# A change to a kernel

A Trainium2 kernel in raw Bass. Each change is traced through the code before it is run; then its result is given, and at the end why.

## The inputs

The reference program's inputs, by name, type and shape:

~~~text
L0_attn_x: float32 [2, 1024, 128]
L0_attn_time_mix_k: float32 [1, 1, 128]
L0_attn_time_mix_v: float32 [1, 1, 128]
L0_attn_time_mix_r: float32 [1, 1, 128]
L0_attn_time_decay: float32 [128]
L0_attn_time_first: float32 [128]
L0_attn_Wk: float32 [128, 128]
L0_attn_Wv: float32 [128, 128]
L0_attn_Wr: float32 [128, 128]
L0_attn_Wo: float32 [128, 128]
L0_ffn_Ws: float32 [128, 8]
L0_ffn_bs: float32 [8]
L0_ffn_Wg: float32 [8, 128, 344]
L0_ffn_Wu: float32 [8, 128, 344]
L0_ffn_Wd: float32 [8, 344, 128]
L1_attn_Wq: float32 [128, 128]
L1_attn_Wk: float32 [128, 128]
L1_attn_Wv: float32 [128, 128]
L1_attn_Wg: float32 [128, 128]
L1_attn_Wo: float32 [128, 128]
L1_attn_gn_w: float32 [128]
L1_attn_gn_b: float32 [128]
L1_ffn_rw1: float32 [128, 128]
L1_ffn_rb1: float32 [128]
L1_ffn_rw2: float32 [128, 8]
L1_ffn_rb2: float32 [8]
L1_ffn_we1: float32 [8, 128, 512]
L1_ffn_be1: float32 [8, 512]
L1_ffn_we2: float32 [8, 512, 128]
L1_ffn_be2: float32 [8, 128]
~~~

## The kernel

This version passes the check below. Parts that the changes do not touch are left out, as marked.

~~~python
from contextlib import ExitStack
import numpy as np
import concourse.bass as bass
# ... lines 4 to 9 stand in the diff
AX = mybir.AxisListType
P = 128
NB, S = 2, 1024
NT = S // P
HALF = 512
NH = S // HALF
HT = HALF // P
E, K = 8, 2
F0, F1 = 344, 512
CH = [-(-F0 // P), -(-F1 // P)]
WD = [2 * F0, F1]
UP = [F0 + CH[0] * P, F1]
WIDE = [WD[k] + CH[k] * P for k in range(2)]
KIND = {0: 0, 2: 0, 3: 1, 5: 1}
CALL = {0: 0, 2: 1, 3: 0, 5: 1}
SUB = {0: 0, 2: 1, 3: 2, 5: 3}
GRP = 4
TILES = K * S // P + E - 1
NG = -(-TILES // GRP)
NSB = GRP * NG
NPAIR = -(-TILES // 2)
PASSES = [(0, 0), (0, 1), (2, 0), (2, 1), (3, 0), (3, 1), (5, 0), (5, 1)]
DRAINED = (1, 3, 5, 7)
H, DH = 16, 8
NCH = S // P
VW = 5 * 32
# ... lines 36 to 44 left out
K_SEG = K_TIE + E * E
K_ONE = K_SEG + E * NT
K_J = K_ONE + E
# ... lines 48 to 50 left out
K_PART = K_QUAD + 4
NCONST = K_PART + 3
B_TRI, B_ONE, B_SEL = 0, P, 2 * P
# ... lines 54 to 56 left out
NBIAS = F1 + P
PITCH = [2.15, 2.25]
LENGTH = [TILES * p for p in PITCH]
EXP, ROOT, ROUTED, MIXED, ADDED = {}, {}, {}, {}, {}
def timetable():
    def back(f, b):
        ADDED[f, b] = EXP[f, b] + LENGTH[KIND[f]] + 8
        return ADDED[f, b] + 16.5
    for b in range(NB):
        ROOT[0, b] = 11.2 + 8.3 * b
        ROUTED[0, b] = ROOT[0, b] + 5 + b
    EXP[0, 0], EXP[0, 1] = 46, 46 + LENGTH[0]
    for b in range(NB):
        ROOT[1, b] = back(0, b)
        MIXED[1, b] = ROOT[1, b] + 5
        ROOT[2, b] = MIXED[1, b] + 31
        ROUTED[2, b] = ROOT[2, b] + 5
        EXP[2, b] = max(ROUTED[2, b] + 29, EXP[2, 0] + LENGTH[0] if b else 0)
    for b in range(NB):
        ROOT[3, b] = back(2, b)
        ROUTED[3, b] = ROOT[3, b] + 5
        EXP[3, b] = max(ROUTED[3, b] + 32, EXP[3, 0] + LENGTH[1] if b else EXP[2, 1] + LENGTH[0] + 3)
    for b in range(NB):
        ROOT[4, b] = back(3, b)
# ... lines 81 to 83 left out
        ROOT[5, b] = MIXED[4, 1] + CHUNK * NCH + 13 + 25 * b
        ROUTED[5, b] = ROOT[5, b] + 6
    EXP[5, 0] = ROOT[5, 1] - 1
    EXP[5, 1] = max(EXP[5, 0] + LENGTH[1], ROUTED[5, 1] + 32)
# ... lines 88 to 91 left out
def weave(*programs):
    due = [[next(program), number] for number, program in enumerate(programs)]
    while due:
        soonest = min(due)
        soonest[0] = next(programs[soonest[1]], None)
        if soonest[0] is None:
            due.remove(soonest)
class Steps:
    def __init__(self, sem, names):
        self.sem, self.names = sem, list(names)
    def done(self, rnd, name):
        return rnd * len(self.names) + (self.names.index(name) + 1)
def heads(ap, *sizes):
    if len(sizes) == 2:
        return ap.rearrange("p (a b) -> p a b", a=sizes[0])
    return ap.rearrange("p (a b c) -> p a b c", a=sizes[0], b=sizes[1])
# ... lines 108 to 113 left out
def build_block(nc, x_in, w0_in, w1_in, cols_in, sq_in, gn_in, const_in, bconst_in, bias_in, rope_in, decay_in, out):
    ctx = ExitStack()
    with ctx:
        def sb(name, shape, dt=F32):
# ... lines 118 to 125 stand in the diff
        sq = sb("sq", [P, NSQ])
        const = sb("const", [P, NCONST])
# ... lines 128 to 135 left out
        xn = sb("xn", [P, NB, NT, P])
        xnT = sb("xnT", [P, NB, 1 + S])
        zT = sb("zT", [P, NB, S])
        lg = sb("lg", [P, 2, NT * E])
# ... lines 140 to 145 left out
        gap = sb("gap", [P, 2, NT])
        tiles_i = sb("tiles_i", [P, E], I32)
        tiles = sb("tiles", [P, 3, E])
        slot = sb("slot", [P, NT * E])
        mine = sb("mine", [P, K, NT * E])
        pos = sb("pos", [P, K * NT])
# ... lines 152 to 161 stand in the diff
        ys = sb("ys", [P, 2, GRP, P])
# ... lines 163 to 169 stand in the diff
            cursor = [0]
            def carve(*shape):
                n = int(np.prod(shape))
                part = ap[:, cursor[0]:cursor[0] + n]
                cursor[0] += n
                assert cursor[0] <= ap.shape[1]
                return heads(part, *shape) if len(shape) > 1 else part
# ... lines 177 to 180 left out
        carve = carver(mixer[:, :])
        rw_pp, rw_aa, rw_bb = (carve(1 + S) for _ in range(3))
        rw_ex = carve(NH, 4, HALF)
# ... lines 184 to 196 stand in the diff
            return heads(zT[:, b, :], NCH, P)
        def r_halves(b):
# ... lines 199 to 201 left out
        bank = [ctx.enter_context(nc.psum_tensor(f"bank{i}", [P, HALF], F32)) for i in range(8)]
        xT, ybank = bank[2:4]
        score, o = bank[5:7], bank[4]
        ld_x = [sem(f"ld_x{b}") for b in range(NB)]
        ld_const = sem("ld_const")
        ld_bconst = sem("ld_bconst")
        ld_bias = sem("ld_bias")
# ... lines 209 to 224 stand in the diff
                for b in range(NB)]
        NM_PE = [Steps(sem(f"norm{b}_pe"), [f"tr{i}" for i in range(NH)]) for b in range(NB)]
        NM_ACT = [Steps(sem(f"norm{b}_act"), [f"xn{t}" for t in range(HT, NT)] + [f"xnT{i}" for i in range(NH)])
# ... lines 228 to 239 stand in the diff
        xT_copied = sem("xT_copied")
        w_copied = sem("w_copied")
        up_ready = sem("up_ready")
        gate_ready = sem("gate_ready")
# ... lines 244 to 250 stand in the diff
        RW_EXPS = Steps(sem("rw_exps"), [f"exp{i}" for i in range(NH)])
        RW_PE = Steps(sem("rw_pe"), ["k0", "v0", "r0", "k1", "r1", "v1"])
        RW_INV = Steps(sem("rw_inv"), [f"{s}{i}" for i in range(NH) for s in ("ln", "inv")])
        RW_OUT = Steps(sem("rw_out"), [f"o{i}" for i in range(NH)])
        RW_POOL = Steps(sem("rw_pool"), [f"{s}{i}" for i in range(NH) for s in ("d1", "den")])
        RW_ACT = Steps(sem("rw_act"), [f"th{i}" for i in range(NH)])
        RW_DVE = Steps(sem("rw_dve"), [f"{s}{i}" for i in range(NH) for s in ("pp", "e1b", "e2b", "p", "e1", "e2")]
# ... lines 258 to 260 left out
        RW_ADD = Steps(sem("rw_add"), [f"x{i}" for i in range(NH)])
# ... lines 262 to 268 left out
        RE_ACT = Steps(sem("re_act"), ["v0", "gate0", "v1", "gate1"] + [s.format(0) for s in TURNED] + ["v2", "gate2"]
# ... lines 270 to 272 left out
        RE_DVE = Steps(sem("re_dve"), ["t1_0", "t2_0", "t1_1", "t2_1"]
# ... lines 274 to 277 left out
        RC_PE = Steps(sem("rc_pe"), ["oN", "gT", "o"])
        RC_ACT = Steps(sem("rc_act"), ["oT", "sq", "gT"])
        RC_DVE = Steps(sem("rc_dve"), ["sum", "cen", "var", "eps", "guess"] + NEWTON + ["norm", "gw", "gb", "og", "x"])
        block = ctx.enter_context(nc.Block())
# ... lines 282 to 289 stand in the diff
            return q // NG * TILES + min(GRP * (q % NG + 1), TILES) - 1
# ... lines 291 to 298 stand in the diff
            return x[:, b * NT + i * HT:b * NT + (i + 1) * HT, :]
        def xT_of(b, a=0, n=S):
            return xnT[:, b, 1 + a:1 + a + n]
        @block.sync
        def _(sp):
# ... lines 304 to 332 stand in the diff
                sp.dma_start(bias_raw, bias_in).then_inc(ld_bias, 16)
                yield 62
                load_w(1)
                sp.dma_start(gn[:], gn_in).then_inc(ld_ret, 16)
                sp.dma_start(rope[:, :, :, :], rope_in).then_inc(ld_ret, 16)
                sp.dma_start(decay[:, :], decay_in).then_inc(ld_ret, 16)
            def results():
                for b in range(NB):
                    for t in range(1, NT, 2):
                        yield ADDED[5, b] + 2 * t + 1
                        sp.wait_ge(ADD.sem, ADD.done(PASSES.index((5, b)), f"b{t}"))
                        part = slice(b * NT + t - 1, b * NT + t + 1)
                        sp.dma_start(out[:, part, :], x[:, part, :]).then_inc(st_out, 16)
            sp.dma_start(x[:, 0:NT, :], x_in[:, 0:NT, :]).then_inc(ld_x[0], 16)
# ... lines 347 to 358 stand in the diff
            mm = nc.tensor.matmul
            owners = [pe.alloc_register(f"owner{i}") for i in range(6)]
            ident = const[:, K_ID:K_ID + P]
            held = {}
            def after(steps, rnd, name):
                pe.wait_ge(steps.sem, steps.done(rnd, name))
            def take(i, steps, rnd, name):
                if i in held:
                    pe.wait_ge(*held[i])
                held[i] = steps.sem, steps.done(rnd, name)
                return bank[i]
            def norm(f, b):
                for i in range(NH):
                    yield ROOT[f, b] + 3.2 + .5 * i
                    to = take(5 + i, NM_ACT[b], f, f"xnT{i}")
                    for t in range(i * HT, (i + 1) * HT):
# ... lines 375 to 377 left out
                        last = nc.tensor.transpose(to[:, (t % HT) * P:(t % HT + 1) * P], xn[:, b, t, :], ident)
                    last.then_inc(NM_PE[b].sem, 1)
            def route(f, b):
                k, v, t0 = KIND[f], SUB[f], ROUTED[f, b]
                if k == 1:
                    for i in range(NH):
                        yield t0 + .9 * i
                        after(NM_ACT[b], f, f"xnT{i}")
                        to = take(5 + i, Z_ACT[b], CALL[f], f"z{i}")
                        mm(to[:], sq[:, M_R1:M_R1 + P], xT_of(b, i * HALF, HALF), start=True, stop=True)\
                            .then_inc(Z_PE[b].sem, 1)
                    t0 += 2.5
                yield t0
                own = 6 if (f, b) == (5, 0) else 7
                to = take(own, RT_DVE[b], v, "lg")
                for t in range(NT):
                    if t % HT == 0 and k == 0:
                        after(NM_ACT[b], f, f"xnT{t // HT}")
                    elif t % HT == 0:
                        after(Z_ACT[b], CALL[f], f"z{t // HT}")
                    src = xT_of(b, t * P, P) if k == 0 else zT[:, b, t * P:(t + 1) * P]
                    last = mm(to[:, t * E:(t + 1) * E], src, colv[:, WS + k * E:WS + (k + 1) * E], start=True, stop=True)
                last.then_inc(RT_PE[b].sem, 1)
                yield t0 + 4.6
                to = take(own, RT_DVE[b], v, "slot")
                after(SETUP, 0, "btri")
                after(RT_DVE[b], v, "carry")
                ones, place, total = bconst[:, B_ONE:B_ONE + P], heads(to[:, 64:128], NT, E), to[:, 128:128 + E]
# ... lines 406 to 420 stand in the diff
                k = KIND[PASSES[p][0]]
                n, q, t = p * TILES + j, p * NG + j // GRP, j % GRP
                if t == 0:
                    pe.wait_ge(xT_copied, q + 1)
                pe.wait_ge(w_copied, n + 1)
                e = owner_of(j) if k else None
                rows_in = xT_kept[:, q % 2, t * P:(t + 1) * P]
                for part in range(2 - k):
                    if k == 0 and part == 0 and n:
                        pe.wait_ge(gate_ready, n)
                    elif n:
                        pe.wait_ge(h_done, n)
# ... lines 433 to 439 stand in the diff
                    last.then_inc(up_ready, 1)
            def project_down(p, j):
                k, n = KIND[PASSES[p][0]], p * TILES + j
                if j % 2 == 0 and n:
                    pe.wait_ge(y_copied, p * NPAIR + j // 2)
# ... lines 445 to 447 left out
                for c in range(CH[k]):
                    n_f = min(P, (F0, F1)[k] - c * P)
                    last = mm(y, hT[0:n_f, n % 2, c * P:(c + 1) * P], w_of(k, e, WD[k] + c * P, P, n_f), start=(c == 0),
                              stop=(k == 0 and c == CH[k] - 1))
                if k == 1:
                    last = mm(y, bconst[:, bass.ds(e * P + B_SEL, P)], bparts[:, F1:NBIAS], start=False, stop=True)
# ... lines 454 to 487 left out
            def rwkv(b):
                t0 = MIXED[1, b]
                for name, at, i, j, own, reader in (
                        ("k", 0, 0, 0, 5, (RW_DVE, "e20")), ("v", 1.7, 0, 1, 6, (RW_DVE, "n20")),
                        ("r", 3.4, 0, 2, 7, (RW_ACT, "th0")), ("k", 6.2, 1, 0, 5, (RW_DVE, "e21")),
                        ("r", 7.9, 1, 2, 7, (RW_ACT, "th1")), ("v", 9.6, 1, 1, 7, (RW_DVE, "n21"))):
                    yield t0 + at
                    if at == 0:
                        after(RW_SET, 0, "bb0")
                    after(NM_ACT[b], 1, f"xnT{i}")
                    to = take(own, reader[0], b, reader[1])
                    mm(to[:], rw_w[:, 2 * j, :], xT_of(b, i * HALF, HALF), start=True, stop=False)
                    mm(to[:], rw_w[:, 2 * j + 1, :], xnT[:, b, i * HALF:(i + 1) * HALF], start=False, stop=True)\
                        .then_inc(RW_PE.sem, 1)
                for i in range(NH):
                    yield t0 + 24 + 3 * i
                    after(RW_DVE, b, f"rwkv{i}")
                    to = take(5 + i, RW_ADD, b, f"x{i}")
                    for t in range(HT):
                        last = mm(to[:, t * P:(t + 1) * P], rw_ex[:, i, 0, t * P:(t + 1) * P], sq[:, M_O:M_O + P],
                                  start=True, stop=True)
                    last.then_inc(RW_OUT.sem, 1)
# ... lines 510 to 633 left out
            def retentions():
                for b in range(NB):
                    yield from retention(b)
# ... lines 637 to 643 left out
        def _(act):
            def after(steps, rnd, name):
                act.wait_ge(steps.sem, steps.done(rnd, name))
# ... lines 647 to 651 left out
            def norm(f, b):
                n = sum(g < f for g in KIND)
                for t in range(HT, NT):
                    yield ROOT[f, b] + 2.2 + .3 * (t - HT)
# ... lines 656 to 662 stand in the diff
                    run(xn[:, b, t, :], x[:, b * NT + t, :], ACT.Identity, NM_ACT[b],
                        scale=root[:, b, 1, t:t + 1], bias=root[:, b, 3, t:t + 1])
# ... lines 665 to 668 left out
            def route(f, b):
# ... lines 670 to 677 left out
                after(RT_DVE[b], v, "gap")
# ... lines 679 to 689 stand in the diff
                    act.wait_ge(up_ready, up_made(last_tile(q - 2), 1))
                n = filled(q % NG) * P
                nc.scalar.activation(xT_kept[:, q % 2, 0:n], xT[:, 0:n], ACT.Copy).then_inc(xT_copied, 1)
            def silu(p, j):
                k, n = KIND[PASSES[p][0]], p * TILES + j
                act.wait_ge(up_ready, up_made(n))
# ... lines 696 to 702 left out
            def experts():
                for p, (f, b) in enumerate(PASSES):
                    k, p0 = KIND[f], drained_from(p)
                    t0, pitch = EXP[f, b], PITCH[k]
                    for j in range(TILES):
# ... lines 708 to 721 left out
                        if j % GRP == 2 and (j // GRP + 1 < NG or p not in DRAINED):
                            yield t0 + j * pitch + 1.1
                            copy_x(p * NG + j // GRP + 1)
            def rwkv(b):
# ... lines 726 to 733 stand in the diff
                    ex = rw_ex[:, i, :, :].rearrange("p a b -> p (a b)")
                    run(ex, ex, ACT.Exp, RW_EXPS)
                def inverse(i):
                    after(RW_POOL, b, f"den{i}")
                    after(RW_DVE, b, f"n2{i}")
                    run(rw_ex[:, i, 3, :], rw_ex[:, i, 1, :], ACT.Ln, RW_INV)
                    after(RW_INV, b, f"ln{i}")
                    run(rw_ex[:, i, 3, :], rw_ex[:, i, 3, :], ACT.Exp, RW_INV, scale=-1.0)
                yield t0 + 5
                gate_half(0)
                yield t0 + 6.3
                exponents(0)
                yield t0 + 9.5
                gate_half(1)
                yield t0 + 12
                exponents(1)
                yield t0 + 16.5
                inverse(0)
                yield t0 + 21
                inverse(1)
# ... lines 754 to 792 left out
            def closing(b, i):
# ... lines 794 to 797 left out
                if r:
                    after(RC_PE, r - 1, "oN")
# ... lines 800 to 810 stand in the diff
                yield from route(0, b)
# ... lines 812 to 820 left out
            def retentions():
                for b in range(NB):
                    yield from retention(b)
# ... lines 824 to 829 left out
            weave(experts(), beside(0), beside(1), retentions(), closings(),
# ... lines 831 to 837 stand in the diff
                pool.wait_ge(steps.sem, steps.done(rnd, name))
            def bias_setup():
                def step(ins):
                    ins.then_inc(SETUP.sem, 1)
# ... lines 842 to 849 left out
                last = "btri"
                for i in range(3):
# ... lines 852 to 864 left out
                    last = f"b{i + 1}"
                after(SETUP, 0, last)
            def rwkv_setup():
                def step(ins):
                    ins.then_inc(RW_SET.sem, 1)
                yield 63
                pool.wait_ge(ld_const, 16 * 2)
                pool.wait_ge(ld_sq, 16)
                for j in range(3):
                    step(nc.gpsimd.tensor_scalar(rw_v[:, j:j + 1], colv[:, MIX + j:MIX + j + 1], -1.0, 1.0, ALU.mult, ALU.add))
                after(RW_SET, 0, "omm2")
                for j in range(3):
                    w = sq[:, M_MIX + j * P:M_MIX + (j + 1) * P]
                    step(nc.gpsimd.tensor_scalar(rw_w[:, 2 * j, :], w, colv[:, MIX + j:MIX + j + 1], None, ALU.mult))
                    step(nc.gpsimd.tensor_scalar(rw_w[:, 2 * j + 1, :], w, rw_v[:, j:j + 1], None, ALU.mult))
                after(RW_EXP, 0, "exp")
                step(nc.gpsimd.tensor_scalar(rw_v[:, 4:5], rw_v[:, 3:4], -1.0, None, ALU.mult))
# ... lines 882 to 913 stand in the diff
                    yield MIXED[1, b] + 14.5 + 4.5 * i
                    after(RW_DVE, b, f"bb{i}")
# ... lines 916 to 931 stand in the diff
                        yield MIXED[4, b] - 2 + CHUNK * (c - 1 if c else 0)
                        after(RE_DVE, b, f"t2_{c}")
                        if c >= 2:
                            after(RE_PE, b, f"tr{c - 2}")
                        elif b:
                            after(RE_PE, b - 1, f"tr{NCH - 2 + c}")
                        if c >= 3:
                            after(RE_PE, b, f"kv{c - 3}")
                        elif b:
                            after(RE_PE, b - 1, f"kv{NCH - 2}")
                        qk, qkg = r_qk[:, c % 2, :], r_qkg[:, c % 3, :]
                        nc.gpsimd.tensor_tensor(qk, r_t1, r_t2, ALU.add).then_inc(RE_POOL.sem, 1)
                        after(RE_POOL, b, f"qk{c}")
                        nc.gpsimd.tensor_tensor(qkg[:, 0:P], qk[:, 0:P], const[:, K_GQ:K_GQ + P], ALU.mult)\
# ... lines 946 to 952 stand in the diff
            def after(steps, rnd, name):
                dve.wait_ge(steps.sem, steps.done(rnd, name))
            def rsqrt_guess(steps, r, var, y, tag=""):
                after(steps, r, "eps" + tag)
                V.tensor_scalar(y.bitcast(I32), var.bitcast(I32), -0.5, RSQRT_MAGIC, ALU.mult, ALU.add).then_inc(steps.sem, 1)
            def newton(steps, r, var, y, t, tag=""):
                last = "guess"
                for i in range(3):
# ... lines 961 to 966 left out
                    last = f"newton{i}c"
# ... lines 968 to 977 left out
            def norm_scaled(f, b):
# ... lines 979 to 982 left out
                V.tensor_scalar(var, mv[:, b, :, 1], 1.0, EPS, ALU.mult, ALU.add).then_inc(NORM[b].sem, 1)
                rsqrt_guess(NORM[b], f, var, y)
# ... lines 985 to 991 stand in the diff
                    V.tensor_scalar(xn[:, b, i, :], x[:, b * NT + i, :], mv[:, b, i, 0:1], y[:, i:i + 1],
                                    ALU.subtract, ALU.mult).then_inc(NORM[b].sem, 1)
            def route(f, b):
                k, v, t0 = KIND[f], SUB[f], ROUTED[f, b] + (4.7 if KIND[f] else 2.2)
                R, own = RT_DVE[b], bank[6 if (f, b) == (5, 0) else 7]
                def step(ins):
                    ins.then_inc(R.sem, 1)
# ... lines 999 to 1004 left out
                last = "lg"
# ... lines 1006 to 1028 left out
                after(R, v, "tile127")
                step(V.tensor_scalar(tiles_i[:], tiles_i[:], 7, None, ALU.logical_shift_right))
                after(R, v, "tiles_i")
                step(V.tensor_copy(tiles[:, 0, :], tiles_i[:]))
                after(R, v, "tiles")
# ... lines 1034 to 1039 left out
                after(R, v, "slot")
                step(V.tensor_tensor(mine[:, :, :], pick[:, :, :], slot[:].unsqueeze(1).to_broadcast([P, K, NT * E]), ALU.mult))
# ... lines 1042 to 1062 stand in the diff
            def product(p, j):
                n = p * TILES + j
                dve.wait_ge(gate_ready, n + 1)
                dve.wait_ge(up_ready, up_made(n, 1))
                if n >= 2:
                    dve.wait_ge(down_done, n - 1)
# ... lines 1069 to 1079 stand in the diff
                    t0, pitch = EXP[f, b], PITCH[k]
                    for j in range(TILES):
# ... lines 1082 to 1090 left out
            def add(f, b):
                p = PASSES.index((f, b))
                def one(s, t):
                    row = x[:, b * NT + t, :]
                    V.scalar_tensor_tensor(row, yg[:, s, t, :], cw[:, b, s, t:t + 1], row, ALU.mult, ALU.add)\
                        .then_inc(ADD.sem, 1)
                for t in range(NT + 2):
                    yield ADDED[f, b] + K * t
                    if t == 0:
                        after(RT_DVE[b], SUB[f], "w1")
# ... lines 1101 to 1107 stand in the diff
                        one(1, t - 1)
                    if t >= 2 and f != 5:
# ... lines 1110 to 1209 left out
                def step(ins):
                    ins.then_inc(RE_DVE.sem, 1)
# ... lines 1212 to 1265 left out
                def step(ins):
                    ins.then_inc(RC_DVE.sem, 1)
# ... lines 1268 to 1330 left out
            def retentions():
                for b in range(NB):
                    yield from retention(b)
# ... lines 1334 to 1345 left out
    const = np.zeros((P, NCONST), f32)
# ... lines 1347 to 1361 left out
    for part in range(3):
# ... lines 1363 to 1367 left out
    inv = (1.0 / f32(10000.0) ** (np.arange(0, DH, 2, dtype=f32) / f32(DH))).astype(f32)
# ... lines 1369 to 1383 left out
    w0 = np.concatenate([a["L0_ffn_Wg"], a["L0_ffn_Wu"], down_rows(a["L0_ffn_Wd"], CH[0])], axis=2)
    w1 = np.concatenate([a["L1_ffn_we1"], down_rows(a["L1_ffn_we2"], CH[1])], axis=2)
# ... lines 1386 to 1399 left out
    for part in range(3):
        bias[32 * part:32 * part + E] = np.concatenate([a["L1_ffn_be1"], a["L1_ffn_be2"]], axis=1)
    const, bconst, decay, rope = constants()
# ... lines 1403 to 1411 left out
~~~

## The check

Each version is built for the chip and then run in the instruction-level simulator with its race detector on. The run must end, and the outputs must be finite and agree with the reference within bounds. A version can fail by a data race, a semaphore race, a deadlock, NaN or inf, wrong values, a read of memory that it has not written, or a refusal by the build. The simulator fills memory that was never written with NaN and refuses most reads of bytes that still belong to an earlier tile.

## Change 1, to the kernel above

~~~diff
--- before.py
+++ after.py
@@ -4,6 +4,7 @@
 from concourse import mybir
 F32 = mybir.dt.float32
 BF16 = mybir.dt.bfloat16
+F16 = mybir.dt.float16
 I32 = mybir.dt.int32
 ALU = mybir.AluOpType
 ACT = mybir.ActivationFunctionType
@@ -118,8 +119,8 @@
             return ctx.enter_context(nc.sbuf_tensor(name, shape, dt))
         def sem(name):
             return ctx.enter_context(nc.semaphore(name))
-        xs_dram = [nc.dram_tensor(f"slots_in{b}", [TILES * P, P], F32).ap() for b in range(NB)]
-        ys_dram = [nc.dram_tensor(f"slots_out{b}", [TILES * P, P], F32).ap() for b in range(NB)]
+        xn_dram = [nc.dram_tensor(f"rows_in{b}", [S, P], F32).ap() for b in range(NB)]
+        y_dram = [nc.dram_tensor(f"rows_out{b}", [K * S + P, P], F32).ap() for b in range(NB)]
         x = sb("x", [P, NB * NT, P])
         w_all = [sb(f"w{k}", [P, E * WIDE[k]]) for k in range(2)]
         colv = sb("colv", [P, NCOL])
@@ -152,10 +153,19 @@
         ended = sb("ended", [P, NSB, E])
         owner = sb("owner", [P, NSB])
         cw = sb("cw", [P, NB, K, NT])
-        idx = sb("idx", [P, NB, K * NT], I32)
+        slot_i = sb("slot_i", [P, 2, K * NT], I32)
+        slot_f = sb("slot_f", [P, 2, K * NT])
+        in_tile = sb("in_tile", [P, K * NT, P], F16)
+        of_tile = sb("of_tile", [P, K * NT, NSB], F16)
+        from_row = sb("from_row", [P, K * NT, NSB], F16)
+        unused = sb("unused", [P, NSB])
+        row_i = sb("row_i", [P, NSB], I32)
+        take_from = sb("take_from", [P, NB, NSB], I32)
+        send_to = sb("send_to", [P, NB, NSB], I32)
+        count = sb("count", [P, P + K * NT + 1])
         te = sb("te", [P, NB * NSB], I32)
         xs = sb("xs", [P, 2, GRP, P])
-        w_up = sb("w_up", [P, 3, UP[0]])
+        w_up = sb("w_up", [P, 2, UP[0]])
         xT_kept = sb("xT_kept", [P, 2, GRP * P])
         gate = sb("gate", [P, 2, CH[0] * P])
         hT = sb("hT", [P, 2, CH[1] * P])
@@ -163,7 +173,7 @@
         yg = sb("yg", [P, K, NT, P])
         with nc.sbuf_tensor("mixer", [P, 3 * (1 + S) + NH * 4 * HALF + HALF + 6 * P + 5], F32) as mixer:
             pass
-        kept = sb("kept", [P, 8960])
+        kept = sb("kept", [P, 8456])
         r_v = sb("r_v", [P, 4, 4 * VW])
         decay = sb("decay", [P, H * P])
         def carver(ap):
@@ -184,13 +194,14 @@
         rw_t = carve(HALF)
         rw_w = carve(6, P)
         rw_v = carve(5)
+        count_i = mixer[:, 0:P + K * NT + 1].bitcast(I32)
         carve = carver(kept[:, :])
         r_t1, r_t2 = (carve(2 * P) for _ in range(2))
         r_qk, r_qkg = carve(2, 2 * P), carve(3, 2 * P)
         r_kT, r_qgT, r_qm = carve(2, P), carve(2, P), carve(2, 4, P)
         r_A = carve(2, H * P)
         r_kv, r_S = carve(P), carve(P)
-        r_ogT, r_osq = (carve(HALF) for _ in range(2))
+        r_ogT = r_osq = carve(HALF)
         r_st = carve(3, HT * H)
         r_mean = carve(HT * H)
         def r_gate(b):
@@ -209,16 +220,15 @@
         ld_sq = sem("ld_sq")
         ld_ret = sem("ld_ret")
         ld_w = [sem(f"ld_w{k}") for k in range(2)]
-        ld_xs = [sem(f"ld_xs{i}") for i in range(2)]
+        ld_xs = [[sem(f"ld_xs{i}_{t}") for t in range(GRP)] for i in range(2)]
         st_out = sem("st_out")
-        zero_made = sem("zero_made")
         zero_kept = sem("zero_kept")
-        st_zero = [sem(f"st_zero{b}") for b in range(NB)]
-        scattered = [sem(f"scattered{b}") for b in range(NB)]
-        gathered = [sem(f"gathered{t}") for t in range(NT)]
+        xn_stored = [sem(f"xn_stored{b}") for b in range(NB)]
+        y_back = [sem(f"y_back{i}") for i in range(NT // 2)]
         mixed = sem("mixed")
         v_zero = sem("v_zero")
         NEWTON = [f"newton{i}{s}" for i in range(3) for s in "abc"]
+        COUNT = Steps(sem("counted"), ["c0", "c1", "c2", "f"])
         SETUP = Steps(sem("setup"), ["bconst", "btri", "p1", "r1", "b1", "p2", "r2", "m2", "b2", "p3", "m3", "b3"])
         NORM = [Steps(sem(f"norm{b}_dve"), ["st0"] + [s for t in range(1, NT) for s in (f"st{t}", f"ag{t - 1}")]
                       + [f"ag{NT - 1}", "eps", "guess"] + NEWTON + ["nmr"] + [f"xn{t}" for t in range(HT)])
@@ -228,12 +238,13 @@
                   for b in range(NB)]
         Z_PE = [Steps(sem(f"hidden{b}_pe"), ["z0", "z1"]) for b in range(NB)]
         Z_ACT = [Steps(sem(f"hidden{b}_act"), ["z0", "z1"]) for b in range(NB)]
-        RT_PE = [Steps(sem(f"route{b}_pe"), ["logits", "count"]) for b in range(NB)]
+        RT_PE = [Steps(sem(f"route{b}_pe"), ["logits", "count", "inv"]) for b in range(NB)]
         RT_ACT = [Steps(sem(f"route{b}_act"), ["tanh"]) for b in range(NB)]
         RT_DVE = [Steps(sem(f"route{b}_dve"),
                         ["lg", "top0", "eq0", "nth0", "pick0", "rest", "top1", "eq1", "nth1", "pick1", "sel", "carry",
-                         "gap", "tile127", "tiles_i", "tiles", "end", "start", "slot", "mine", "pos", "idx",
-                         "ended", "owner", "te", "w0", "w1"]) for b in range(NB)]
+                         "gap", "tile127", "tiles_i", "tiles", "end", "start", "slot", "mine", "pos", "slot_i", "tile_i", "in_i",
+                         "tile", "in", "eq", "rows", "in0", "in1",
+                         "ended", "owner", "te", "unused", "row_i", "take", "send", "w0", "w1"]) for b in range(NB)]
         RES = [Steps(sem(f"res{b}"), [f"res{i}" for i in range(NH)]) for b in range(NB)]
         ADD = Steps(sem("add"), ["a0"] + [s for t in range(1, NT) for s in (f"a{t}", f"b{t - 1}")] + [f"b{NT - 1}"])
         xT_ready = sem("xT_ready")
@@ -244,7 +255,7 @@
         h_done = sem("h_done")
         down_done = sem("down_done")
         y_copied = sem("y_copied")
-        st_ys = [sem(f"st_ys{i}") for i in range(2)]
+        y_sent = [sem(f"y_sent{i}") for i in range(4)]
         RW_SET = Steps(sem("rw_set"), [f"omm{i}" for i in range(3)] + [f"w{i}" for i in range(6)]
                        + ["neg", "pp0", "aa0", "bb0"])
         RW_EXP = Steps(sem("rw_exp"), ["exp"])
@@ -282,8 +293,6 @@
         def w_of(k, e, start, n, rows=P):
             view = heads(w_all[k][0:rows, :], E, WIDE[k])[:, bass.ds(e, 1), start:start + n]
             return view.rearrange("p a b -> p (a b)")
-        def rows(slots, g, n=GRP):
-            return slots.rearrange("(j p) d -> p j d", p=P)[:, g * GRP:g * GRP + n, :]
         def filled(g):
             return min(GRP, TILES - g * GRP)
         def last_tile(q):
@@ -291,8 +300,11 @@
         def up_made(n, part=0):
             two = TILES * len([f for f, _ in PASSES if KIND[f] == 0])
             return 2 * n + part + 1 if n < two else two + n + 1
-        def per_token(ap):
-            return ap.unsqueeze(2).to_broadcast([P, HT, P])
+        def xs_landed(q, t):
+            return 16 * len([g for g in range(q % 2, q + 1, 2) if t < filled(g % NG)])
+        def y_sent_by(p, m):
+            return 16 * (p * sum(min(2, TILES - 2 * i) for i in range(m % 4, NPAIR, 4))
+                         + sum(min(2, TILES - 2 * i) for i in range(m % 4, m + 1, 4)))
         def by_tile(ap):
             return ap[:].rearrange("p (e t) -> p t e", t=NT)
         def x_rows(b, i):
@@ -304,29 +316,29 @@
             def load_w(k):
                 for e in range(E):
                     sp.dma_start(w_all[k][:, e * WIDE[k]:(e + 1) * WIDE[k]], (w0_in, w1_in)[k][e]).then_inc(ld_w[k], 16)
-            def zero(b):
-                for g in range(NG):
-                    n = filled(g)
-                    sp.dma_start(rows(xs_dram[b], g, n), heads(zT[:, 1, 0:n * P], n, P)).then_inc(st_zero[b], 16)
-            def loads():
+            def rows_in():
+                for f in KIND:
+                    for b in range(NB):
+                        for i in range(NH):
+                            yield ROOT[f, b] + 3.6 + i
+                            steps, last = (NORM[b], f"xn{HT - 1}") if i == 0 else (NM_ACT[b], f"xn{NT - 1}")
+                            sp.wait_ge(steps.sem, steps.done(f, last))
+                            to = xn_dram[b].rearrange("(t p) d -> p t d", p=P)[:, i * HT:(i + 1) * HT, :]
+                            sp.dma_start(to, xn[:, b, i * HT:(i + 1) * HT, :]).then_inc(xn_stored[b], 16)
+            def rows_back():
                 for p, (f, b) in enumerate(PASSES):
-                    k = KIND[f]
-                    for g in range(NG):
-                        yield EXP[f, b] + max(GRP * (g - 1.5) * PITCH[k], -3.4)
-                        q, n = p * NG + g, filled(g)
-                        if g == 0:
-                            sp.wait_ge(scattered[b], 16 * K * NT * (SUB[f] + 1))
-                        if q >= 2:
-                            sp.wait_ge(xT_ready, q - 1)
-                        sp.dma_start(xs[:, q % 2, 0:n, :], rows(xs_dram[b], g, n)).then_inc(ld_xs[q % 2], 16)
-            def stores():
-                for p, (f, b) in enumerate(PASSES):
-                    k = KIND[f]
-                    for g in range(NG):
-                        yield EXP[f, b] + (GRP * (g + 1) + 2) * PITCH[k]
-                        q, n = p * NG + g, filled(g)
-                        sp.wait_ge(y_copied, p * NPAIR + min(GRP // 2 * (g + 1), NPAIR))
-                        sp.dma_start(rows(ys_dram[b], g, n), ys[:, q % 2, 0:n, :]).then_inc(st_ys[q % 2], 16)
+                    source = y_dram[b][0:K * S, :].rearrange("(s t p) d -> p s t d", p=P, s=K)
+                    for i in range(NT // 2):
+                        for s in range(K):
+                            yield ADDED[f, b] - 4 + K * i + s
+                            if i + s == 0:
+                                for m in range(NPAIR - 4, NPAIR):
+                                    sp.wait_ge(y_sent[m % 4], y_sent_by(p, m))
+                                if p == 0:
+                                    sp.wait_ge(SETUP.sem, SETUP.done(0, "b3"))
+                            if s == 0 and p:
+                                sp.wait_ge(ADD.sem, ADD.done(p - 1, f"b{2 * i + 1}"))
+                            sp.dma_start(yg[:, s, 2 * i:2 * i + 2, :], source[:, s, 2 * i:2 * i + 2, :]).then_inc(y_back[i], 16)
             def later_loads():
                 yield 60
                 sp.dma_start(sq[:, :], sq_in).then_inc(ld_sq, 16)
@@ -347,12 +359,9 @@
             sp.dma_start(const[:, :], const_in).then_inc(ld_const, 16)
             sp.dma_start(colv[:, :], cols_in).then_inc(ld_const, 16)
             sp.dma_start(bconst_raw, bconst_in).then_inc(ld_bconst, 16)
-            sp.wait_ge(zero_made, 1)
-            zero(0)
+            sp.dma_start(x[:, NT:2 * NT, :], x_in[:, NT:2 * NT, :]).then_inc(ld_x[1], 16)
             load_w(0)
-            sp.dma_start(x[:, NT:2 * NT, :], x_in[:, NT:2 * NT, :]).then_inc(ld_x[1], 16)
-            zero(1)
-            weave(loads(), stores(), later_loads(), results())
+            weave(rows_in(), rows_back(), later_loads(), results())
             sp.wait_ge(st_out, 16 * NB * NT // 2)
         @block.tensor
         def _(pe):
@@ -406,15 +415,24 @@
                 mm(place, btri[:, :], by_tile(sel), start=True, stop=False)
                 mm(place, ones, by_tile(carry), start=False, stop=True)
                 mm(total, ones, by_tile(carry)[:, NT - 1, :], start=True, stop=True).then_inc(RT_PE[b].sem, 1)
+                yield t0 + 9
+                to = take(own, RT_DVE[b], v, "row_i")
+                for i in range(K * NT):
+                    if i % NT == 0:
+                        yield t0 + 9 + .5 * i / NT
+                        after(RT_DVE[b], v, f"in{i // NT}")
+                    last = mm(to[:, 160:160 + NSB], in_tile[:, i, :], from_row[:, i, :], start=(i == 0),
+                              stop=(i == K * NT - 1))
+                last.then_inc(RT_PE[b].sem, 1)
             def load_owner(b, j):
                 pe.reg_load(owners[j % len(owners)], te[0:1, b * NSB + j:b * NSB + j + 1])
             def owner_of(j):
                 return pe.snap(owners[j % len(owners)], min_val=0, max_val=E - 1)
             def transpose_in(q):
-                pe.wait_ge(ld_xs[q % 2], 16 * (q // 2 + 1))
                 if q:
                     pe.wait_ge(xT_copied, q)
                 for t in range(filled(q % NG)):
+                    pe.wait_ge(ld_xs[q % 2][t], xs_landed(q, t))
                     last = nc.tensor.transpose(xT[:, t * P:(t + 1) * P], xs[:, q % 2, t, :], ident)
                 last.then_inc(xT_ready, 1)
             def project_up(p, j):
@@ -433,7 +451,7 @@
                     for c in range(CH[k]):
                         to = bank[part][:, c * P:(c + 1) * P]
                         start_col = part * F0 + c * P
-                        last = mm(to, w_up[:, n % 3, start_col:start_col + P], rows_in, start=True, stop=(k == 0))
+                        last = mm(to, w_up[:, n % 2, start_col:start_col + P], rows_in, start=True, stop=(k == 0))
                         if k == 1:
                             last = mm(to, bparts[:, c * P:(c + 1) * P], bconst[:, bass.ds(e * P + B_SEL, P)],
                                       start=False, stop=True)
@@ -656,7 +674,7 @@
                     if t == HT:
                         after(NORM[b], f, "nmr")
                         if f:
-                            act.wait_ge(scattered[b], 16 * K * NT * n)
+                            act.wait_ge(xn_stored[b], 16 * NH * n)
                             after(NM_PE[b], f - 1, f"tr{NH - 1}")
                         else:
                             act.wait_ge(ld_x[b], 16)
@@ -679,11 +697,11 @@
                 run(gap[:, 1, :], gap[:, 0, :], ACT.Tanh, RT_ACT[b], scale=0.5)
             def copy_w(p, j):
                 k, n = KIND[PASSES[p][0]], p * TILES + j
-                if n >= 3:
-                    act.wait_ge(up_ready, up_made(n - 3, 1))
+                if n >= 2:
+                    act.wait_ge(up_ready, up_made(n - 2, 1))
                 load_owner(PASSES[p][1], j)
                 e = act.snap(owners[j % len(owners)], min_val=0, max_val=E - 1)
-                nc.scalar.activation(w_up[:, n % 3, 0:UP[k]], w_of(k, e, 0, UP[k]), ACT.Copy).then_inc(w_copied, 1)
+                nc.scalar.activation(w_up[:, n % 2, 0:UP[k]], w_of(k, e, 0, UP[k]), ACT.Copy).then_inc(w_copied, 1)
             def copy_x(q):
                 act.wait_ge(xT_ready, q + 1)
                 if q >= 2:
@@ -726,8 +744,6 @@
                 t0 = MIXED[1, b]
                 def gate_half(i):
                     after(RW_PE, b, f"r{i}")
-                    if b:
-                        act.wait_ge(st_zero[1], 16 * NG)
                     run(zT[:, b, i * HALF:(i + 1) * HALF], bank[7][:], ACT.Tanh, RW_ACT, scale=0.5)
                 def exponents(i):
                     after(RW_DVE, b, f"e2{i}")
@@ -800,11 +816,11 @@
                 run(r_oT, o[:], ACT.Copy, RC_ACT)
                 yield t0 + 2
                 after(RC_DVE, r, "cen")
+                if r:
+                    after(RC_PE, r - 1, "o")
                 run(r_osq, r_o, ACT.Square, RC_ACT)
                 yield t0 + 10.2
                 after(RC_PE, r, "gT")
-                if r:
-                    after(RC_PE, r - 1, "o")
                 run(r_ogT, bank[7][:], ACT.Copy, RC_ACT)
             def beside(b):
                 yield from norm(0, b)
@@ -831,7 +847,6 @@
                   last_block(0), last_block(1))
         @block.gpsimd
         def _(pool):
-            nc.gpsimd.memset(zT[:, 1, 0:HALF], 0.0).then_inc(zero_made, 1)
             nc.gpsimd.memset(xnT[:, :, 0:1], 0.0).then_inc(zero_kept, 1)
             nc.gpsimd.memset(r_v[:, :, :], 0.0).then_inc(v_zero, 1)
             def after(steps, rnd, name):
@@ -882,32 +897,39 @@
                 for buf, value in ((rw_pp, -1e30), (rw_aa, 0.0), (rw_bb, 0.0)):
                     step(nc.gpsimd.memset(buf[:, 0:1], value))
                 after(RW_SET, 0, "bb0")
-            def offset(b, s, t):
-                return bass.IndirectOffsetOnAxis(idx[:, b, s * NT + t:s * NT + t + 1], 0)
-            def scatter(f, b):
-                t0 = ROUTED[f, b] + (9.7 if KIND[f] else 7.2)
-                for t in range(NT):
-                    for s in range(K):
-                        yield t0 + K * t + s
-                        if t + s == 0:
-                            after(RT_DVE[b], SUB[f], "idx")
-                            after(NM_ACT[b], f, f"xn{NT - 1}")
-                            if f == 0:
-                                pool.wait_ge(st_zero[b], 16 * NG)
-                        pool.indirect_dma_start(xs_dram[b], offset(b, s, t), xn[:, b, t, :], None).then_inc(scattered[b], 16)
-            def gather(f, b):
-                p = PASSES.index((f, b))
-                for t in range(NT):
-                    for s in range(K):
-                        yield ADDED[f, b] - 4 + K * t + s
-                        if t + s == 0:
-                            for q in (p * NG + NG - 2, p * NG + NG - 1):
-                                pool.wait_ge(st_ys[q % 2], 16 * (q // 2 + 1))
-                            if p == 0:
-                                after(SETUP, 0, "b3")
-                        if s == 0 and p:
-                            after(ADD, p - 1, f"b{t}")
-                        pool.indirect_dma_start(yg[:, s, t, :], None, ys_dram[b], offset(b, s, t)).then_inc(gathered[t], 16)
+            def counts():
+                yield 0
+                nc.gpsimd.iota(count_i[:, 0:P], [[1, P]], base=0, channel_multiplier=0).then_inc(COUNT.sem, 1)
+                nc.gpsimd.iota(count_i[:, P:P + K * NT], [[P, K * NT]], base=1, channel_multiplier=1).then_inc(COUNT.sem, 1)
+                nc.gpsimd.iota(count_i[:, P + K * NT:P + K * NT + 1], [[1, 1]], base=K * S + 1, channel_multiplier=1)\
+                    .then_inc(COUNT.sem, 1)
+                after(COUNT, 0, "c2")
+                nc.gpsimd.tensor_copy(count[:], count_i[:]).then_inc(COUNT.sem, 1)
+            def rows_in():
+                for p, (f, b) in enumerate(PASSES):
+                    for j in range(TILES):
+                        yield EXP[f, b] + (j - 5) * PITCH[KIND[f]]
+                        q, t = p * NG + j // GRP, j % GRP
+                        if j == 0:
+                            after(RT_DVE[b], SUB[f], "take")
+                            pool.wait_ge(xn_stored[b], 16 * NH * (SUB[f] + 1))
+                        if t == 0 and q >= 2:
+                            pool.wait_ge(xT_ready, q - 1)
+                        own = bass.IndirectOffsetOnAxis(take_from[:, b, j:j + 1], 0)
+                        pool.indirect_dma_start(xs[:, q % 2, t, :], None, xn_dram[b], own).then_inc(ld_xs[q % 2][t], 16)
+            def rows_out():
+                for p, (f, b) in enumerate(PASSES):
+                    for j in range(TILES):
+                        yield EXP[f, b] + (j + 3) * PITCH[KIND[f]]
+                        m = j // 2
+                        if j == 0:
+                            after(RT_DVE[b], SUB[f], "send")
+                            if p >= NB:
+                                after(ADD, p - NB, f"b{NT - 1}")
+                        pool.wait_ge(y_copied, p * NPAIR + m + 1)
+                        own = bass.IndirectOffsetOnAxis(send_to[:, b, j:j + 1], 0)
+                        pool.indirect_dma_start(y_dram[b], own, ys[:, m % 4 // 2, m % 2 * 2 + j % 2, :], None)\
+                            .then_inc(y_sent[m % 4], 16)
             def rwkv(b):
                 for i in range(NH):
                     den, e1, e2 = (rw_ex[:, i, a, :] for a in range(1, 4))
@@ -916,16 +938,6 @@
                     nc.gpsimd.tensor_tensor(den, e1, rw_bb[:, i * HALF:(i + 1) * HALF], ALU.mult).then_inc(RW_POOL.sem, 1)
                     after(RW_POOL, b, f"d1{i}")
                     nc.gpsimd.tensor_tensor(den, den, e2, ALU.add).then_inc(RW_POOL.sem, 1)
-            def rows_of(b):
-                yield from scatter(0, b)
-                yield from gather(0, b)
-                yield from rwkv(b)
-                yield from scatter(2, b)
-                yield from gather(2, b)
-                yield from scatter(3, b)
-                yield from gather(3, b)
-                yield from scatter(5, b)
-                yield from gather(5, b)
             def retentions():
                 for b in range(NB):
                     for c in range(NCH):
@@ -946,7 +958,7 @@
                             .then_inc(RE_POOL.sem, 1)
                         nc.gpsimd.tensor_tensor(qkg[:, P:2 * P], qk[:, P:2 * P], const[:, K_GK:K_GK + P], ALU.mult)\
                             .then_inc(RE_POOL.sem, 1)
-            weave(bias_setup(), rwkv_setup(), rows_of(0), rows_of(1), retentions())
+            weave(counts(), bias_setup(), rwkv_setup(), rows_in(), rows_out(), rwkv(0), rwkv(1), retentions())
         @block.vector
         def _(dve):
             V = nc.vector
@@ -985,7 +997,7 @@
                 newton(NORM[b], f, var, y, t)
                 V.scalar_tensor_tensor(shift, mv[:, b, :, 0], -1.0, y, ALU.mult, ALU.mult).then_inc(NORM[b].sem, 1)
                 if f:
-                    dve.wait_ge(scattered[b], 16 * K * NT * n)
+                    dve.wait_ge(xn_stored[b], 16 * NH * n)
                     after(NM_PE[b], f - 1, f"tr{NH - 1}")
                 for i in range(HT):
                     yield ROOT[f, b] + 2 + .3 * i
@@ -1042,21 +1054,51 @@
                 after(R, v, "mine")
                 step(V.tensor_reduce(pos[:], mine[:, :, :].rearrange("p s (t e) -> p (s t) e", e=E), AX.X, ALU.add))
                 after(R, v, "pos")
-                step(V.tensor_copy(idx[:, b, :], pos[:]))
+                step(V.tensor_copy(slot_i[:, 0, :], pos[:]))
+                after(R, v, "slot_i")
+                step(V.tensor_scalar(slot_i[:, 1, :], slot_i[:, 0, :], 7, None, ALU.logical_shift_right))
+                step(V.tensor_scalar(slot_i[:, 0, :], slot_i[:, 0, :], P - 1, None, ALU.bitwise_and))
+                after(R, v, "tile_i")
+                step(V.tensor_copy(slot_f[:, 1, :], slot_i[:, 1, :]))
+                after(R, v, "in_i")
+                step(V.tensor_copy(slot_f[:, 0, :], slot_i[:, 0, :]))
                 yield t0 + 6
+                after(R, v, "tile")
+                step(V.tensor_tensor(of_tile[:, :, :], slot_f[:, 1, :].unsqueeze(2).to_broadcast([P, K * NT, NSB]),
+                                     const[:, K_J:K_J + NSB].unsqueeze(1).to_broadcast([P, K * NT, NSB]), ALU.is_equal))
+                after(R, v, "eq")
+                after(COUNT, 0, "f")
+                step(V.tensor_tensor(from_row[:, :, :], of_tile[:, :, :],
+                                     count[:, P:P + K * NT].unsqueeze(2).to_broadcast([P, K * NT, NSB]), ALU.mult))
+                for s in range(K):
+                    yield t0 + 6.5 + s
+                    if s == 0:
+                        after(R, v, "in")
+                    part = slice(s * NT, (s + 1) * NT)
+                    step(V.tensor_tensor(in_tile[:, part, :], slot_f[:, 0, part].unsqueeze(2).to_broadcast([P, NT, P]),
+                                         count[:, 0:P].unsqueeze(1).to_broadcast([P, NT, P]), ALU.is_equal))
+                yield t0 + 8
                 j = const[:, K_J:K_J + NSB].unsqueeze(2).to_broadcast([P, NSB, E])
                 step(V.tensor_tensor(ended[:, :, :], j, tiles[:, 1, :].unsqueeze(1).to_broadcast([P, NSB, E]), ALU.is_ge))
                 after(R, v, "ended")
                 step(V.tensor_reduce(owner[:], ended[:, :, :], AX.X, ALU.add))
                 after(R, v, "owner")
                 step(V.tensor_scalar(te[:, b * NSB:(b + 1) * NSB], owner[:], float(E - 1), None, ALU.min))
-                yield t0 + 7
+                yield t0 + 9
+                after(RT_PE[b], v, "inv")
+                rows = own[:, 160:160 + NSB]
+                step(V.tensor_scalar(unused[:], rows, 0.0, count[:, P + K * NT:P + K * NT + 1], ALU.is_equal, ALU.mult))
+                step(V.tensor_scalar(row_i[:], rows, -1.0, None, ALU.add))
+                after(R, v, "row_i")
+                step(V.tensor_scalar(take_from[:, b, :], row_i[:], S - 1, None, ALU.bitwise_and))
+                step(V.scalar_tensor_tensor(send_to[:, b, :], row_i[:], 0.0, unused[:], ALU.add, ALU.add))
+                yield t0 + 10
                 after(RT_ACT[b], v, "tanh")
                 for s, sign in enumerate((0.25, -0.25)):
                     step(V.tensor_scalar(cw[:, b, s, :], gap[:, 1, :], sign, 0.25, ALU.mult, ALU.add))
                 if k == 1:
                     for i in range(NH):
-                        yield t0 + 9 + i
+                        yield t0 + 11 + i
                         after(NM_ACT[b], f, f"xn{NT - 1}")
                         V.scalar_tensor_tensor(x_rows(b, i), xn[:, b, i * HT:(i + 1) * HT, :], 0.5, x_rows(b, i),
                                                ALU.mult, ALU.add).then_inc(RES[b].sem, 1)
@@ -1069,11 +1111,13 @@
                 V.tensor_tensor(hT[:, n % 2, 0:CH[0] * P], gate[:, n % 2, :], bank[1][:, 0:CH[0] * P], ALU.mult)\
                     .then_inc(h_done, 1)
             def copy_y(p, m):
-                q, n = p * NG + m // 2, min(2, TILES - 2 * m)
+                n = min(2, TILES - 2 * m)
                 dve.wait_ge(down_done, p * TILES + 2 * m + n)
-                if m % 2 == 0 and q >= 2:
-                    dve.wait_ge(st_ys[q % 2], 16 * (q // 2))
-                V.tensor_copy(ys[:, q % 2, m % 2 * 2:m % 2 * 2 + n, :], heads(ybank[:, 0:n * P], n, P)).then_inc(y_copied, 1)
+                if m >= 4:
+                    dve.wait_ge(y_sent[m % 4], y_sent_by(p, m - 4))
+                elif p:
+                    dve.wait_ge(y_sent[m], y_sent_by(p - 1, NPAIR - 4 + m))
+                V.tensor_copy(ys[:, m % 4 // 2, m % 2 * 2:m % 2 * 2 + n, :], heads(ybank[:, 0:n * P], n, P)).then_inc(y_copied, 1)
             def experts():
                 for p, (f, b) in enumerate(PASSES):
                     k, p0 = KIND[f], drained_from(p)
@@ -1101,7 +1145,7 @@
                         if KIND[f] == 1:
                             after(RES[b], CALL[f], f"res{NH - 1}")
                     if t < NT:
-                        dve.wait_ge(gathered[t], 16 * K * (p + 1))
+                        dve.wait_ge(y_back[t // 2], 16 * K * (p + 1))
                         one(0, t)
                     if 1 <= t <= NT:
                         after(ADD, p, f"a{t - 1}")
~~~

### Trace

1. Hunks in order.
- F16 is added. `xs_dram`/`ys_dram` become `xn_dram` [1024,128] and `y_dram` [2048+128,128].
- `idx` is replaced by `slot_i`, `slot_f`, `in_tile`, `of_tile`, `from_row`, `unused`, `row_i`, `take_from`, `send_to`, `count`. `w_up` goes from 3 slots to 2 and `kept` from 8960 to 8456.
- `count_i` aliases the head of `mixer`; `r_ogT = r_osq` share bytes.
- Semaphores: `ld_xs[2][4]`, `xn_stored`, `y_back[4]`, `y_sent[4]`, COUNT; new steps in RT_PE and RT_DVE.
- Sync: `rows_in` stores xn, `rows_back` loads yg; zero fills go.
- PE: an "inv" matmul group in the routing bank, per-tile `ld_xs` waits, `n % 2`.
- ACT: `n >= 2` wait, moved RC_PE wait. Pool: iota, gather, scatter. DVE: new routing steps, `copy_y` slots.

2. Constants. TILES = 2*1024/128+7 = 23, NG = 6, NSB = 24, NPAIR = 12, K*NT = 16.

3. Space, per partition. New: slot_i 128, slot_f 128, in_tile 16*128*2 = 4096, of_tile 768, from_row 768, unused 96, row_i 96, take_from 192, send_to 192, count 145*4 = 580; sum 7044. Removed: idx 128, w_up slot UP[0] = 344+384 = 728 words = 2912, kept 504*4 = 2016; sum 5056. Growth is about 2 KB. The unchanged total cannot be formed, as several allocations are left out. In `kept`, merging frees 512 words and the shrink is 504, so the carve ends no higher against its limit.

4. Does merging `r_ogT` and `r_osq` race? Round r: ACT writes osq after "cen" and, for r>0, RC_PE "o" of r-1. That PE step is the reader of ogT. DVE presumably reduces osq at "var"; the ogT copy waits for RC_PE "gT" of r, which transposes the gated output `og`, made after var, norm and gw. The RC_DVE order "var" ... "og" puts the osq read before gT. Closed on the step names; the reading lines are left out.

5. `w_up` with two slots. `copy_w` for n waits `up_made(n-2, 1)`. For kind 0, 2n+part+1 counts part 1 of tile n-2, the last reader of that slot; for kind 1 it is two+n+1. Closed. ACT's copy position in `experts` is left out: could it deadlock? If ACT issues copy_w(n+2) before silu(n), then PE up(n) must be complete first. PE up(n) part 0 waits `gate_ready >= n`, i.e. silu(n-1), earlier on ACT. For part 1, `h_done` n needs product(n-1), which needs down_done n-2. If the copy issued two ahead comes before silu(n), up(n) part 1 needs only earlier work. If copies ran three ahead, copy_w(n+3) before silu(n) would need up(n+1), which needs silu(n): a cycle. The printed old wait at n-3 permits such a lead, and the ACT schedule at lines 708 to 721 is unchanged and unseen. This cannot be settled there; the copied lead is unknown.

6. `count_i` aliases `mixer[:,0:145]`, which is rw_pp's region. `rwkv_setup` memsets rw_pp[:,0:1] on Pool at time 63, after iota at 0. Does Pool wait on the copy? `after(COUNT,0,"c2")` covers iota to copy. The copy reads count_i and rwkv_setup later writes column 0 on Pool without a COUNT "f" wait. The Trainium skill's GPSIMD page says a core starts N+1 when it has finished its own share of N; so Pool's wait `after(RW_SET, 0, "omm2")`, on a Pool step issued after the copy, covers the copy before the memset. Other rw_pp writes by DVE come after `RW_SET "bb0"` paths and after routing waited COUNT "f" on DVE. DVE waits `after(COUNT, 0, "f")` in route(0,0), long before rwkv. Closed.

7. iota operands: `[[1,P]]` with width 128 gives 0..127; `[[128,16]]`, base 1, multiplier 1 gives 1+p+128i; i runs s*8+t, so values reach 2048. The last is 2049+p. Values sit in `count` as fp32. `from_row` is F16: integers above 2048 would round, yet the largest product is 2048 = 1+127+1920, exact in fp16. fp16 is exact for integers up to 2048. Closed by the constant 1 and K*S.

8. The inverse matmul. out[slot, tile] = sum over rows of in_tile[p,i,slot] * from_row[p,i,tile]. Operands F16 with fp32 PSUM, each slot has at most one contributor, so the sum is row+1 or 0. Stationary in_tile[:, i, :] is 128x128, output 128x24. `to[:, 160:184]` lies inside the 512 columns. start=(i==0) clears the bits over the bank, not data; score logits at 0:64, place 64:128, total 128:136 are finished groups by then. Does every group started earlier end before? `take(own, RT_DVE, "row_i")` waits on the held pair `slot` of this routing, and "in0" is later still. But a yield stands inside the loop: could another program use bank 7 between i=0 and i=8? `take` records held[7] as "row_i" at the start, so another taker on PE would wait for row_i, which needs this very matmul group to be finished on the same queue. The wait would then stand in the PE queue before the group's second half: deadlock, if some taker of bank `own` falls in that half-unit window. yields: t0+9, then t0+9 again at i=0, then t0+9.5 at i=8. The window is [t0+9, t0+9.5].

9. The hazard in that step holds more widely: between "slot" and "inv" another taker of bank 7 may come, at t0+4.6..t0+9, but it waits only on "slot" of this route, which is done by DVE work independent of later PE work. Then the inv take would wait for that taker's reader. Bank 7 is written by logits of another batch: ROUTED[0,0] = 16.2, ROUTED[0,1] = 19.5+5+1 = 25.5. For b=0 the window is 25.2 to 25.7 with t0 = 16.2.

10. Now route(0,1) has its `yield t0` at 25.5, where it takes bank 7. `weave` picks the smallest due time. The b=0 inv has dues 25.2 (take), 25.2 for i=0..7, then 25.7 for i=8. Check ROUTED[0,1]: ROOT[0,1] = 11.2+8.3 = 19.5, ROUTED = 19.5+5+1 = 25.5. So 25.5 < 25.7 and route(0,1)'s logits come first if both programs are separate entries in PE's weave. On PE the i loop: at i=8, `i % NT == 0` yields t0 + 9 + .5*8/8 = 25.7.

11. The PE queue at that point: inv matmuls i=0..7 of b=0; then at 25.5 `take(7, RT_DVE[1], 0, "lg")` with 7 in `held`, whose entry is RT_DVE[0] "row_i". PE waits for "row_i", the DVE step after `after(RT_PE[b], v, "inv")`. "inv" is incremented by the i=15 matmul, issued on PE only after 25.7, behind this wait. So PE waits on DVE, DVE waits on PE.

12. Are the two routes woven in parallel on PE? The PE weave line is left out. On ACT, `weave(experts(), beside(0), beside(1), retentions(), ...)` is printed, with `beside(b)` running `norm(0, b)` then `route(0, b)`. ACT's `beside` programs are per batch; PE's `retentions` has the same form as ACT's. The timetable with staggered 8.3 and 5+b values is meant for such weaving. Sequencing inside one program b=0 then b=1 would avoid it, but PE's route takes (f, b) and names per-batch steps.

13. Test the earlier takes for the same b=1: norm(0,1) takes banks 5 and 6 at 22.7 and 23.2, not 7. So nothing else shifts the 25.5 due; `beside(1)` proceeds in due order. k = 0, so t0 has no 2.5 offset, and own is 7 for both batches.

14. Remaining places. `xs_landed(23 tiles)`: t=3 absent in group 5, filled = 3, counted by q parity, right. `y_sent_by`: m%4 slots, j pairs 12, last pair one tile, right. Scatter indices: real rows are row_i, unused slots are row_i = -1 plus 2049+p = 2048+p, inside K*S+P = 2176 rows and unique. `take_from` = row_i & 1023, with -1 giving 1023, in range. `rows_back` waits the final four `y_sent` counts.

15. Ranking. The cycle at step 11 is met in the first routing and follows from issue order alone, provided PE weaves the two batches separately. The possible w_up lead of step 5 would likewise be a deadlock. No race or value fault was found among the printed lines. The forecast is a hang: PE stops at bank 7's `take` for batch 1 while half of batch 0's inverse group is unissued.

Verdict before the run: it deadlocks (chance of passing: 22 in 100).

### Result

The version deadlocked.

~~~text
DeadlockException: Deadlock detected!
simulate(): machine quiescent with 18 timeline(s) still parked — deadlock:
  core 0 I-11291: parked on SemWait { wait: SyncWait { sync_type: semaphore, id: 144, ant_name: Some("route1_dve"), wait_mode: sem_ge_imm, wait_value: Some(13), wait_reg: None }, receive_overhead_ns: 8 }
  core 0 I-14422: parked on SemWait { wait: SyncWait { sync_type: semaphore, id: 143, ant_name: Some("route0_dve"), wait_mode: sem_ge_imm, wait_value: Some(36), wait_reg: None }, receive_overhead_ns: 8 }
  core 0 I-16122: parked on SemWait { wait: SyncWait { sync_type: semaphore, id: 139, ant_name: Some("route0_pe"), wait_mode: sem_ge_imm, wait_value: Some(3), wait_reg: None }, receive_overhead_ns: 7 }
[cut]
~~~

## Trying a fix

Step 11 found it. `route0_pe` at 3 is DVE's wait for "inv"; `route0_dve` at 36 is Pool's for "take"; `route1_dve` at 13 is ACT's for "gap". PE's own entry is likely in the cut part. Bank 7's group must be issued unbroken.

~~~diff
--- before.py
+++ after.py
@@ -420,5 +420,4 @@
                 for i in range(K * NT):
                     if i % NT == 0:
-                        yield t0 + 9 + .5 * i / NT
                         after(RT_DVE[b], v, f"in{i // NT}")
                     last = mm(to[:, 160:160 + NSB], in_tile[:, i, :], from_row[:, i, :], start=(i == 0),
@@ -1072,5 +1071,5 @@
                                      count[:, P:P + K * NT].unsqueeze(2).to_broadcast([P, K * NT, NSB]), ALU.mult))
                 for s in range(K):
-                    yield t0 + 6.5 + s
+                    yield t0 + 6.5 + .25 * s
                     if s == 0:
                         after(R, v, "in")
~~~

Batch 0's sixteen matmuls now all enter the PE queue at 25.2, before batch 1's take at 25.5. PE waits for "in1" there, so DVE's "in1" moves from 26.1-less-0.2 to 25.15, ahead of that wait; it needs only earlier DVE work and the counts. Risks: the unseen `copy_w` lead of step 5, and unused slots of several tiles writing the same spare rows of `y_dram`, which the deadlock could have hidden. Chance of passing: 57 in 100.

The patched version failed with a data race.

~~~text
RaceCondition: Single-core race (core 0)
WRITE(rows_out0) without proper synchronization with prior op WRITE(rows_out0) that updates y_sent0 to 32, but this WRITE only waited on y_sent0 >= 0. Both are SDMA packets (numbered per (queue, engine) ring, over the whole run, in the order their producers registered them): prior is packet #11 on SWDGE queue 0 (qPoolDynamic) engine 13; current is packet #15 on SWDGE queue 0 (qPoolDynamic) engine 13: same ring (engine 13), but no packet from #11 up to (not including) #15 carries DMB or WB, and a bit on the later packet itself orders nothing before it. Remedy: DMB or WB on the earlier packet (o [cut]
[cut]
~~~

### A second try, on top of the first

The first fault is gone: the run now gets to the scatters, where a second fault shows that the deadlock hid. Two writes to `rows_out0` on ring 13 are unordered; the prior one brings `y_sent0` to 32, so it is tile 1 of pass 0, and the message does not print the later one's tile. Filled slots go to distinct rows, but an empty slot of partition p gets -1 + 2049 + p = 2048 + p whatever its tile. Step 14 calls these unique, which holds within one scatter only. Two part-filled tiles write one row, and `rows_out` waits for no earlier scatter. Each tile needs its own spare rows, 2048 + 128 * j + p; waiting for every scatter instead would serialise the sends. `K_J` holds j, so `unused` can be made in place.

~~~diff
--- before.py
+++ after.py
@@ -121,5 +121,5 @@
             return ctx.enter_context(nc.semaphore(name))
         xn_dram = [nc.dram_tensor(f"rows_in{b}", [S, P], F32).ap() for b in range(NB)]
-        y_dram = [nc.dram_tensor(f"rows_out{b}", [K * S + P, P], F32).ap() for b in range(NB)]
+        y_dram = [nc.dram_tensor(f"rows_out{b}", [K * S + NSB * P, P], F32).ap() for b in range(NB)]
         x = sb("x", [P, NB * NT, P])
         w_all = [sb(f"w{k}", [P, E * WIDE[k]]) for k in range(2)]
@@ -245,5 +245,5 @@
                          "gap", "tile127", "tiles_i", "tiles", "end", "start", "slot", "mine", "pos", "slot_i", "tile_i", "in_i",
                          "tile", "in", "eq", "rows", "in0", "in1",
-                         "ended", "owner", "te", "unused", "row_i", "take", "send", "w0", "w1"]) for b in range(NB)]
+                         "ended", "owner", "te", "spare", "unused", "row_i", "take", "send", "w0", "w1"]) for b in range(NB)]
         RES = [Steps(sem(f"res{b}"), [f"res{i}" for i in range(NH)]) for b in range(NB)]
         ADD = Steps(sem("add"), ["a0"] + [s for t in range(1, NT) for s in (f"a{t}", f"b{t - 1}")] + [f"b{NT - 1}"])
@@ -1087,5 +1087,8 @@
                 after(RT_PE[b], v, "inv")
                 rows = own[:, 160:160 + NSB]
-                step(V.tensor_scalar(unused[:], rows, 0.0, count[:, P + K * NT:P + K * NT + 1], ALU.is_equal, ALU.mult))
+                step(V.tensor_scalar(unused[:], const[:, K_J:K_J + NSB], float(P), count[:, P + K * NT:P + K * NT + 1],
+                                     ALU.mult, ALU.add))
+                after(R, v, "spare")
+                step(V.scalar_tensor_tensor(unused[:], rows, 0.0, unused[:], ALU.is_equal, ALU.mult))
                 step(V.tensor_scalar(row_i[:], rows, -1.0, None, ALU.add))
                 after(R, v, "row_i")
~~~

An empty slot of tile j now goes to row 2048 + 128 * j + p, at most 5119, inside 2048 + 24 * 128 = 5120 rows. No two scatters of a pass share a row, and passes two apart wait for ADD. fp32 holds these values exactly, SBUF does not grow, and the new "spare" step shifts every later count by name. A further race or a bound on the values behind this one is the remaining risk. Chance of passing: 72 in 100.

The patched version passed the check.

The run confirms both repairs together, in the simulator and not on a chip; the earlier "in1" step was not tested alone. Both faults are cured without an added wait between scatters. The group gives up its pause for other PE work. "Must be issued unbroken" is stricter than needed: in this kernel, where other writers of the bank come through `take`, only work whose wait depends on the group's own end must stay out of it. That `K_J` holds j rests on its use in `of_tile` and `ended`; the lines that fill it are left out.

"waits for no earlier scatter" is too broad: from pair 4, `y_copied` implies `copy_y`'s wait for pair m - 4, and from pass 2 on `rows_out` waits for `ADD`.

## Why change 1 failed

PE starts its matmuls in program order, and a wait holds back the matmuls issued after it, so a wait must not stand ahead of the work that satisfies it. Before the change, the printed routing groups had no yield between their `take` and last matmul. A chip would hang too; the Trainium skill's page on debugging hangs names unsatisfiable semaphore waits.

The second rule: even within one ring, a write after an earlier write is not ordered by the ring, so unordered scatters need distinct rows. Before the change, rows went only to their own slots, one per choice of a token, and whole tiles were stored to separate row ranges.

The trace in hindsight. The forecast was right, and step 11 decided it. Step 12 rested on PE's left-out weave line; the parked waits fit it.

Step 14's "unique" holds only within one scatter, so step 15's "No race" missed the shared spare rows, which the second run reported. `rows_back` reads only the first K*S rows, so that race could not reach the outputs through it; it still failed the check.

Step 4 rested on step names. Step 5's doubt about `w_up` is settled for this check: the patched version keeps the change's `copy_w` lines and two slots, and passes.

To carry over. When a new accumulation group claims a bank by a hold whose release depends on its own last matmul, check with the timetable's numbers whether any yield inside the group lets another taker of that bank, or any other wait that depends on that matmul, enter the same engine's queue first. When unused slots are sent to spare rows, check that the rows are distinct across all unordered scatters, not just within one.
